# Merged adapter and gate setup projection, re-laid early scratch, and matrix-engine warm-up in the routed low-rank FFN kernel

A Trainium2 kernel in raw Bass, reviewed for correctness before it was run.

## The reference

~~~python
import numpy as np
import jax
import jax.numpy as jnp
def _softmax(x, axis=-1):
    return jax.nn.softmax(x, axis=axis)
def _gelu(x):
    return jax.nn.gelu(x, approximate=True)
def _silu(x):
    return jax.nn.silu(x)
def _sigmoid(x):
    return jax.nn.sigmoid(x)
def _layernorm(x, axis=-1, eps=1e-05):
    m = jnp.mean(x, axis=axis, keepdims=True)
    v = jnp.var(x, axis=axis, keepdims=True)
    return (x - m) / jnp.sqrt(v + eps)
def _scatter_add(tgt, idx, src, axis=0):
    return tgt.at[idx].add(src)
def _segment_sum(src, seg, n):
    return jax.ops.segment_sum(src, seg, n)
kernel_name = 'mk_adaln_ffn_d1_seqx_r2_61f93a'
def setup_inputs(seed: int=0):
    np.random.seed(seed)
    _w = jnp.asarray
    def _rec_inputs():
        import jax
        import jax.numpy as jnp
        _rk = jax.random.key(seed)
        x = -7.109e-05 + 0.9999 * jax.random.normal(jax.random.fold_in(_rk, 1), (8, 512, 2048), jnp.float32)
        _lenS = 512 - jax.random.randint(jax.random.fold_in(_rk, 7), (8,), 0, max(1, 512 // 4) + 1, jnp.int32)
        _lenS2 = 512 - jax.random.randint(jax.random.fold_in(_rk, 8), (8,), 0, max(1, 512 // 4) + 1, jnp.int32)
        itok_B_4_50 = jax.random.randint(jax.random.fold_in(_rk, 11), (8,), 4, 51, jnp.int32)
        return (x, itok_B_4_50)
    x, itok_B_4_50 = _rec_inputs()
    def _L0_cond_setup():
        import jax, jax.numpy as jnp
        import numpy as np
        RANK = 16
        ALPHA = 16.0
        SCALING = ALPHA / RANK
        key = jax.random.key(seed)
        k1, k2, k3, k4 = jax.random.split(key, 4)
        batch, n_tok, d_in, d_out, n_adapters, rank = (8, 1024, 2048, 2048, 64, RANK)
        x = jax.random.normal(k1, (batch, n_tok, d_in), dtype=jnp.float32)
        A = jax.random.normal(k2, (n_adapters, d_out, rank), dtype=jnp.float32) * 0.02
        B = jax.random.normal(k3, (n_adapters, rank, d_in), dtype=jnp.float32)
        adapter_ids = jax.random.randint(k4, (batch,), 0, n_adapters, dtype=jnp.int32)
        return {'x': x, 'A': A, 'B': B, 'adapter_ids': adapter_ids}
    _L0_cond_all = _L0_cond_setup()
    _L0_cond_in = {k: v for k, v in _L0_cond_all.items() if k in ('A', 'B')}
    del _L0_cond_all
    def _L0_ffn_setup():
        import jax, jax.numpy as jnp
        import numpy as np
        BATCH, TOK, DIM, OUT = (4, 1024, 2048, 2048)
        E, R, TOP_K = (8, 16, 2)
        SCALING = 16.0 / R
        key = jax.random.key(seed)
        ks = jax.random.split(key, 6)
        return {'x': jax.random.normal(ks[0], (BATCH, TOK, DIM), dtype=jnp.float32), 'W_base': jax.random.normal(ks[1], (OUT, DIM), dtype=jnp.float32) / np.sqrt(DIM), 'b_base': jax.random.normal(ks[2], (OUT,), dtype=jnp.float32) * 0.01, 'W_gate': jax.random.normal(ks[3], (E, DIM), dtype=jnp.float32) * 0.01, 'A': jax.random.normal(ks[4], (E, R, DIM), dtype=jnp.float32) / np.sqrt(DIM), 'B': jax.random.normal(ks[5], (OUT, OUT // OUT * R * 0 + R), dtype=jnp.float32)[None].repeat(E, 0) * 0.0 + jax.random.normal(ks[5], (E, OUT, R), dtype=jnp.float32) * 0.02}
    _L0_ffn_all = _L0_ffn_setup()
    _L0_ffn_in = {k: v for k, v in _L0_ffn_all.items() if k in ('W_base', 'b_base', 'W_gate', 'A', 'B')}
    del _L0_ffn_all
    return {'x': x, 'itok_B_4_50': itok_B_4_50, 'L0_cond_A': _L0_cond_in['A'], 'L0_cond_B': _L0_cond_in['B'], 'L0_ffn_W_base': _L0_ffn_in['W_base'], 'L0_ffn_b_base': _L0_ffn_in['b_base'], 'L0_ffn_W_gate': _L0_ffn_in['W_gate'], 'L0_ffn_A': _L0_ffn_in['A'], 'L0_ffn_B': _L0_ffn_in['B']}
def reference(x, itok_B_4_50, L0_cond_A, L0_cond_B, L0_ffn_W_base, L0_ffn_b_base, L0_ffn_W_gate, L0_ffn_A, L0_ffn_B):
    import jax
    import jax.numpy as jnp
    def _L0_cond_ref(x, A, B, adapter_ids):
        import jax, jax.numpy as jnp
        import numpy as np
        RANK = 16
        ALPHA = 16.0
        SCALING = ALPHA / RANK
        B_req = B[adapter_ids]
        A_req = A[adapter_ids]
        Bx = jnp.einsum('bni,bri->bnr', x, B_req)
        out = jnp.einsum('bnr,bor->bno', Bx, A_req)
        return out * SCALING
    def _L0_ffn_ref(x, W_base, b_base, W_gate, A, B):
        import jax, jax.numpy as jnp
        import numpy as np
        BATCH, TOK, DIM, OUT = (4, 1024, 2048, 2048)
        E, R, TOP_K = (8, 16, 2)
        SCALING = 16.0 / R
        result = jnp.einsum('bnd,od->bno', x, W_base) + b_base
        logits = jnp.einsum('bnd,ed->bne', x, W_gate)
        probs = jax.nn.softmax(logits.astype(jnp.float32), axis=-1)
        top_p, top_i = jax.lax.top_k(probs, TOP_K)
        top_p = top_p / jnp.sum(top_p, axis=-1, keepdims=True)
        top_p = top_p.astype(x.dtype)
        route_w = jnp.sum(jax.nn.one_hot(top_i, E, dtype=x.dtype) * top_p[..., None], axis=-2)
        h = jnp.einsum('bnd,erd->bner', x, A)
        hw = h * route_w[..., None]
        delta = jnp.einsum('bner,eor->bno', hw, B)
        return result + delta * SCALING
    x = x + _L0_ffn_ref(_L0_cond_ref(x, L0_cond_A, L0_cond_B, itok_B_4_50), L0_ffn_W_base, L0_ffn_b_base, L0_ffn_W_gate, L0_ffn_A, L0_ffn_B)
    return x
_drawn_inputs = setup_inputs
def setup_inputs(seed=0):
    import zlib
    import numpy as np
    out = dict(_drawn_inputs(seed))
    spreads = {}
    factors = {'L0_ffn_b_base': 8.0}
    for name, (base, spread) in spreads.items():
        noise = np.random.default_rng([zlib.crc32(name.encode()), seed]).standard_normal(out[name].shape)
        drawn = base * np.exp(spread * noise) if base else spread * noise
        out[name] = jnp.asarray(drawn.astype(out[name].dtype))
    for name, factor in factors.items():
        out[name] = (out[name] * factor).astype(out[name].dtype)
    return out
~~~

## The kernel before

This version passed the check below.

~~~python
from contextlib import ExitStack
import concourse.bass as bass
from concourse import mybir
F32 = mybir.dt.float32
BF16 = mybir.dt.bfloat16
I32 = mybir.dt.int32
ALU = mybir.AluOpType
ACT = mybir.ActivationFunctionType
AX_X = mybir.AxisListType.X
P = 128
BATCH, TOK, DIM = 8, 512, 2048
RANK = 16
EXPERTS = 8
CH = DIM // P
QUARTERS = 4
QW = DIM // QUARTERS
QC = CH // QUARTERS
SLOTS = 4
ROUNDS = BATCH // SLOTS
STRIPS = 4
SUB = TOK // P
OUT_BANKS = 4
PARTS = 3
HOLD = RANK + EXPERTS
QUAD = P // 4
SP_GATHERS, ACT_GATHERS = (0, 2, 4, 6, 7), (1, 3, 5)
A_STEPS = 2
G_STEPS = A_STEPS + QUARTERS
def place(b):
    return 2 * (b % SLOTS) + b // SLOTS
def adaln_ffn_kernel(nc, xT, ids, A, B, WT, bias, WgT, AeT, BeT, fold, spread, block8, rank_desc, ident, out):
    with ExitStack() as ctx:
        def sb(name, shape, dt):
            return ctx.enter_context(nc.sbuf_tensor(name, shape, dt))
        def ps(name, shape):
            return ctx.enter_context(nc.psum_tensor(name, shape, F32))
        def sem(name):
            return ctx.enter_context(nc.semaphore(name))
        x_sb = sb("x_sb", [P, SLOTS, CH, TOK], F32)
        w_ring = x_sb[:, SLOTS - 1, :, :].rearrange("p (s c) n -> p s c n", s=QUARTERS)
        aeT_sb = x_sb[:, SLOTS - 2, 0:QC, :].rearrange("p c n -> p (c n)").rearrange(
            "p (c n) -> p c n", c=CH)
        early = x_sb[:, SLOTS - 2, QC:3 * QC, :].rearrange("p c n -> p (c n)")
        a_raw = early[:, 0:DIM].rearrange("p (b c r) -> p b c r", b=BATCH, c=CH)
        own_sb = early[:, DIM:DIM + BATCH * P].rearrange("p (b k r) -> p b k r", b=BATCH, r=RANK)
        a_m1 = sb("a_m1", [P, DIM], F32)
        a_sb = a_m1[:, :].rearrange("p (c b r) -> p c b r", c=CH, b=BATCH)
        a_cols = a_m1[:, :].rearrange("p (c k) -> p c k", c=CH)
        m0_sb = sb("m0_sb", [P, DIM], F32)
        m_sb = [m0_sb, a_m1]
        b_raw = sb("b_raw", [P, SLOTS, CH, RANK], F32)
        b_sb = sb("b_sb", [P, SLOTS, CH, 2, RANK], F32)
        be_sb = sb("be_sb", [P, DIM], F32)
        wg_sb = sb("wg_sb", [P, CH, EXPERTS], F32)
        bias_sb = sb("bias_sb", [P, CH], F32)
        ids_sb = sb("ids_sb", [1, BATCH], I32)
        g_parts = sb("g_parts", [P, 2, PARTS, QW], BF16)
        g_rest = sb("g_rest", [P, 2, QW], F32)
        g_stack = sb("g_stack", [PARTS * QUAD, SLOTS, DIM], BF16)
        lg_sb = sb("lg_sb", [P, HOLD], F32)
        head_sb = sb("head_sb", [P, BATCH, HOLD], F32)
        h_sb = sb("h_sb", [P, BATCH, RANK], F32)
        hd_sb = sb("hd_sb", [P, 2, EXPERTS, RANK], F32)
        fold_sb = sb("fold_sb", [PARTS * QUAD, ROUNDS, P], BF16)
        fold_cur = sb("fold_cur", [PARTS * QUAD, P], BF16)
        block8_sb = sb("block8_sb", [P, EXPERTS, RANK], F32)
        desc_sb = sb("desc_sb", [P, SUB, EXPERTS], F32)
        ident_sb = sb("ident_sb", [P, P], F32)
        bx_sb = sb("bx_sb", [P, TOK], F32)
        z_sb = sb("z_sb", [P, SUB, EXPERTS, RANK], F32)
        zt_sb = sb("zt_sb", [P, 2, TOK], F32)
        e_a = sb("e_a", [P, SUB, EXPERTS], F32)
        e_b = sb("e_b", [P, SUB, EXPERTS], F32)
        e_c = sb("e_c", [P, SUB, EXPERTS], F32)
        e_d = sb("e_d", [P, SUB, EXPERTS], F32)
        col = sb("col", [P, 8, SUB], F32)
        out_ps = [ps(f"out_ps{i}", [P, TOK]) for i in range(OUT_BANKS)]
        m_ps = [ps(f"m_ps{i}", [P, QW]) for i in range(2)]
        bx_ps = ps("bx_ps", [P, TOK])
        tok_ps = ps("tok_ps", [P, TOK])
        hold_ps = tok_ps[:, 0:SUB * HOLD].rearrange("p (s h) -> p s h", s=SUB)
        head_ps = tok_ps[:, 0:BATCH * HOLD].rearrange("p (b h) -> p b h", b=BATCH)
        ids_loaded = sem("ids_loaded")
        a_loaded = sem("a_loaded")
        be_loaded = sem("be_loaded")
        ae_loaded = sem("ae_loaded")
        consts_loaded = sem("consts_loaded")
        ident_loaded = sem("ident_loaded")
        b_loaded = [sem(f"b_loaded{i}") for i in range(SLOTS)]
        a_packed = sem("a_packed")
        own_ready = sem("own_ready")
        b_ready = sem("b_ready")
        w_loaded = [sem(f"w_loaded{i}") for i in range(QUARTERS)]
        w_used = sem("w_used")
        x_loaded = [sem(f"x_loaded{i}") for i in range(SLOTS)]
        x_stored = [sem(f"x_stored{i}") for i in range(SLOTS)]
        h_done = sem("h_done")
        lg_done = sem("lg_done")
        head_done = sem("head_done")
        dve_early = sem("dve_early")
        g_part1 = sem("g_part1")
        g_part2 = sem("g_part2")
        g_part3 = sem("g_part3")
        act_stacked = sem("act_stacked")
        dve_stacked = sem("dve_stacked")
        hd_ready = sem("hd_ready")
        fold_ready = sem("fold_ready")
        bx_done = sem("bx_done")
        bx_ready = sem("bx_ready")
        hold_done = sem("hold_done")
        step = sem("step")
        shifted = sem("shifted")
        exp_ready = sem("exp_ready")
        z_ready = sem("z_ready")
        zt_done = sem("zt_done")
        zt_ready = sem("zt_ready")
        m_done = sem("m_done")
        m_ready = sem("m_ready")
        out_done = sem("out_done")
        out_ready = sem("out_ready")
        N_CONSTS = 6
        block = ctx.enter_context(nc.Block())
        def gather_a(eng, b, index):
            p = place(b)
            eng.dma_start(a_raw[:, p:p + 1, :, :], A[bass.ds(index, 1)].rearrange("a p c r -> p a c r")).then_inc(a_loaded, 16)
        def pack_a(c0, copy):
            return copy(a_sb[:, c0:c0 + QC, :, :], a_raw[:, :, c0:c0 + QC, :].rearrange("p b c r -> p c b r"))
        def stack_g(h, j, k, copy):
            for s in range(SLOTS):
                last = copy(g_stack[k * QUAD:(k + 1) * QUAD, s, bass.ds(h * (2 * QW) + j * QW, QW)],
                            g_parts[s * QUAD:(s + 1) * QUAD, j, k, :])
            return last
        @block.sync
        def _(sp):
            sp.dma_start(ids_sb[:, :], ids).then_inc(ids_loaded, 16)
            def load_w(q, s):
                sp.dma_start(w_ring[:, s, :, :], WT[q, s]).then_inc(w_loaded[s], 16)
            load_w(0, 0)
            sp.wait_ge(ids_loaded, 16)
            which = [None] * BATCH
            for b in SP_GATHERS:
                which[b] = sp.value_load(ids_sb[0:1, b:b + 1], min_val=0, max_val=A.shape[0] - 1)
                gather_a(sp, b, which[b])
            for s in range(1, QUARTERS):
                load_w(0, s)
            for b in ACT_GATHERS:
                which[b] = sp.value_load(ids_sb[0:1, b:b + 1], min_val=0, max_val=B.shape[0] - 1)
            def load_b(b, s):
                sp.dma_start(b_raw[:, s:s + 1, :, :], B[bass.ds(which[b], 1)].rearrange("a p c r -> p a c r")).then_inc(b_loaded[s], 16)
            def load_x(b, s, quarters=range(QUARTERS)):
                for q in quarters:
                    sp.dma_start(x_sb[:, s, q * QC:(q + 1) * QC, :], xT[b, q]).then_inc(x_loaded[s], 16)
            load_b(0, 0)
            with sp.Fori(1, QUARTERS) as q:
                for s in range(QUARTERS):
                    sp.wait_ge(w_used, q * QUARTERS + (s + 1 - QUARTERS))
                    sp.dma_start(w_ring[:, s, :, :], WT[bass.ds(q, 1), s].rearrange("a p c n -> p (a c) n")).then_inc(w_loaded[s], 16)
                sp.dma_start(x_sb[:, 0, bass.ds(q * QC - QC, QC), :],
                             xT[0, bass.ds(q - 1, 1)].rearrange("a p c n -> p (a c) n")).then_inc(x_loaded[0], 16)
            sp.dma_start(aeT_sb, AeT).then_inc(ae_loaded, 16)
            load_x(0, 0, [QUARTERS - 1])
            sp.dma_start(be_sb[:, :], BeT).then_inc(be_loaded, 16)
            load_b(1, 1)
            load_x(1, 1)
            sp.wait_ge(w_used, QUARTERS * QUARTERS)
            sp.wait_ge(head_done, 1)
            for s in range(2, SLOTS):
                load_b(s, s)
                load_x(s, s)
            def store(b, s, pieces=(QC,) * QUARTERS):
                c = 0
                for n in pieces:
                    sp.wait_ge(out_ready, b * CH + c + n)
                    sp.dma_start(out[b, c // QC, :, c % QC:c % QC + n, :], x_sb[:, s, c:c + n, :]).then_inc(x_stored[s], 16)
                    c += n
            for s in range(SLOTS):
                store(s, s)
                if s > 0:
                    sp.wait_ge(x_stored[s - 1], 16 * QUARTERS)
                    load_b(SLOTS + s - 1, s - 1)
                    load_x(SLOTS + s - 1, s - 1)
            sp.wait_ge(x_stored[SLOTS - 1], 16 * QUARTERS)
            load_b(BATCH - 1, SLOTS - 1)
            load_x(BATCH - 1, SLOTS - 1)
            for s in range(SLOTS - 1):
                store(SLOTS + s, s)
                sp.wait_ge(x_stored[s], ROUNDS * 16 * QUARTERS)
            last = (QC,) * (QUARTERS - 1) + (QC // 2,) + (1,) * (QC // 2)
            store(BATCH - 1, SLOTS - 1, last)
            sp.wait_ge(x_stored[SLOTS - 1], 16 * (QUARTERS + len(last)))
        @block.gpsimd
        def _(pool):
            def double_b(b):
                pool.wait_ge(b_loaded[b % SLOTS], 16 * (b // SLOTS + 1))
                if b >= SLOTS:
                    pool.wait_ge(bx_done, b - SLOTS + 1)
                pool.tensor_copy(b_sb[:, b % SLOTS, :, :, :],
                                 b_raw[:, b % SLOTS, :, :].unsqueeze(2).to_broadcast([P, CH, 2, RANK])).then_inc(b_ready, 1)
            for b in range(BATCH):
                double_b(b)
        @block.scalar
        def _(act):
            act.wait_ge(ids_loaded, 16)
            for b in ACT_GATHERS:
                gather_a(act, b, act.value_load(ids_sb[0:1, b:b + 1], min_val=0, max_val=A.shape[0] - 1))
            act.dma_start(ident_sb[:, :], ident).then_inc(ident_loaded, 16)
            act.dma_start(wg_sb[:, :, :], WgT).then_inc(consts_loaded, 16)
            act.dma_start(bias_sb[:, :], bias).then_inc(consts_loaded, 16)
            act.dma_start(fold_sb[:, :, :], fold).then_inc(consts_loaded, 16)
            act.dma_start(block8_sb[:, :, :], block8).then_inc(consts_loaded, 16)
            act.dma_start(desc_sb[:, :, :], rank_desc).then_inc(consts_loaded, 16)
            act.dma_start(lg_sb[:, 0:RANK], spread).then_inc(consts_loaded, 16)
            act.wait_ge(a_loaded, 16 * BATCH)
            for c0 in (QC, 3 * QC):
                pack_a(c0, lambda o, i: act.activation(o, i, ACT.Copy)).then_inc(a_packed, 1)
            with act.Fori(0, QUARTERS // 2) as h:
                for j in range(2):
                    act.wait_ge(w_used, h * (2 * QUARTERS) + (j + 1) * QUARTERS)
                    act.activation(g_parts[:, j, 0, :], m_ps[j][:, :], ACT.Copy).then_inc(g_part1, 1)
                    act.wait_ge(dve_early, h * 2 + (A_STEPS + j + 1))
                    act.activation(g_parts[:, j, 1, :], g_rest[:, j, :], ACT.Copy).then_inc(g_part2, 1)
                    act.wait_ge(g_part2, h * 2 + (j + 1))
                    for k in range(2):
                        stacked = stack_g(h, j, k, lambda o, i: act.activation(o, i, ACT.Copy))
                    stacked.then_inc(act_stacked, 1)
            def copy_m(g, s, q):
                act.wait_ge(m_done, g * (SLOTS * QUARTERS) + (s * QUARTERS + q + 1))
                if s >= 2:
                    act.wait_ge(out_done, g * (SLOTS * CH) + (s - 1) * CH)
                act.activation(m_sb[s % 2][:, q * QW:(q + 1) * QW], m_ps[q % 2][:, :], ACT.Copy).then_inc(m_ready, 1)
            with act.Fori(0, ROUNDS) as g:
                for s in range(SLOTS):
                    act.wait_ge(bx_done, g * SLOTS + (s + 1))
                    if s >= 1:
                        act.wait_ge(hold_done, g * SLOTS + s)
                    act.activation(bx_sb[:, :], bx_ps[:, :], ACT.Copy).then_inc(bx_ready, 1)
                    act.wait_ge(shifted, g * SLOTS + (s + 1))
                    act.activation(e_b[:, :, :], e_a[:, :, :], ACT.Exp).then_inc(exp_ready, 1)
                    for q in range(QUARTERS):
                        copy_m(g, s, q)
                    act.wait_ge(zt_done, g * SLOTS + (s + 1))
                    act.activation(zt_sb[:, s % 2, :], bx_ps[:, :], ACT.Copy).then_inc(zt_ready, 1)
        @block.vector
        def _(dve):
            dve.wait_ge(a_loaded, 16 * BATCH)
            for c0 in (0, 2 * QC):
                pack_a(c0, dve.tensor_copy).then_inc(dve_early, 1)
            dve.wait_ge(ident_loaded, 16)
            dve.tensor_copy(own_sb, ident_sb[:, :].rearrange("p (b r) -> p b r", b=BATCH).unsqueeze(2).to_broadcast(
                [P, BATCH, P // RANK, RANK])).then_inc(own_ready, 1)
            with dve.Fori(0, QUARTERS // 2) as h:
                for j in range(2):
                    dve.wait_ge(g_part1, h * 2 + (j + 1))
                    dve.tensor_tensor(g_rest[:, j, :], m_ps[j][:, :], g_parts[:, j, 0, :], ALU.subtract).then_inc(dve_early, 1)
                    dve.wait_ge(g_part2, h * 2 + (j + 1))
                    dve.tensor_tensor(g_parts[:, j, 2, :], g_rest[:, j, :], g_parts[:, j, 1, :], ALU.subtract).then_inc(g_part3, 1)
                    dve.wait_ge(g_part3, h * 2 + (j + 1))
                    stack_g(h, j, 2, dve.tensor_copy).then_inc(dve_stacked, 1)
            dve.wait_ge(lg_done, 1)
            dve.tensor_scalar(lg_sb[:, RANK:HOLD], tok_ps[:, 0:EXPERTS], 0.5, None, ALU.mult).then_inc(dve_early, 1)
            dve.wait_ge(h_done, 1)
            dve.tensor_copy(h_sb[:, :, :].rearrange("p b r -> p (b r)"), bx_ps[:, 0:P]).then_inc(dve_early, 1)
            dve.wait_ge(head_done, 1)
            dve.tensor_copy(head_sb[:, :, :], head_ps).then_inc(dve_early, 1)
            def wide(c):
                return col[:, c, :].unsqueeze(2).to_broadcast([P, SUB, EXPERTS])
            N_STEPS = 18
            def routing(g, s):
                count = [0]
                def then(ins):
                    count[0] += 1
                    ins.then_inc(step, 1)
                    dve.wait_ge(step, g * (SLOTS * N_STEPS) + (s * N_STEPS + count[0]))
                dve.wait_ge(hold_done, g * SLOTS + (s + 1))
                logits = hold_ps[:, :, RANK:HOLD]
                then(dve.tensor_reduce(col[:, 0, :], logits, AX_X, ALU.max))
                dve.tensor_tensor(e_a[:, :, :], logits, wide(0), ALU.subtract).then_inc(shifted, 1)
                dve.wait_ge(exp_ready, g * SLOTS + (s + 1))
                then(dve.tensor_reduce(col[:, 1, :], e_b[:, :, :], AX_X, ALU.add))
                then(dve.reciprocal(col[:, 6, :], col[:, 1, :]))
                then(dve.tensor_tensor(e_a[:, :, :], e_b[:, :, :], wide(6), ALU.mult))
                then(dve.tensor_reduce(col[:, 2, :], e_a[:, :, :], AX_X, ALU.max))
                then(dve.tensor_tensor(e_b[:, :, :], e_a[:, :, :], wide(2), ALU.is_equal))
                then(dve.tensor_tensor(e_c[:, :, :], e_b[:, :, :], desc_sb[:, :, :], ALU.mult))
                then(dve.tensor_reduce(col[:, 3, :], e_c[:, :, :], AX_X, ALU.max))
                then(dve.tensor_tensor(e_b[:, :, :], e_c[:, :, :], wide(3), ALU.is_equal))
                then(dve.scalar_tensor_tensor(out=e_c[:, :, :], in0=e_b[:, :, :], scalar=-2.0, in1=e_a[:, :, :],
                                              op0=ALU.mult, op1=ALU.add))
                then(dve.tensor_reduce(col[:, 4, :], e_c[:, :, :], AX_X, ALU.max))
                then(dve.tensor_tensor(e_d[:, :, :], e_c[:, :, :], wide(4), ALU.is_equal))
                then(dve.tensor_tensor(e_c[:, :, :], e_d[:, :, :], desc_sb[:, :, :], ALU.mult))
                then(dve.tensor_reduce(col[:, 5, :], e_c[:, :, :], AX_X, ALU.max))
                then(dve.tensor_tensor(e_d[:, :, :], e_c[:, :, :], wide(5), ALU.is_equal))
                dve.tensor_tensor(col[:, 6, :], col[:, 2, :], col[:, 4, :], ALU.add)
                then(dve.tensor_tensor(e_c[:, :, :], e_b[:, :, :], e_d[:, :, :], ALU.add))
                dve.reciprocal(col[:, 7, :], col[:, 6, :])
                then(dve.tensor_tensor(e_d[:, :, :], e_a[:, :, :], e_c[:, :, :], ALU.mult))
                then(dve.tensor_tensor(e_a[:, :, :], e_d[:, :, :], wide(7), ALU.mult))
                assert count[0] == N_STEPS
                if s >= 1:
                    dve.wait_ge(zt_done, g * SLOTS + s)
                for t in range(SUB):
                    dve.tensor_tensor(z_sb[:, t, :, :],
                                      hold_ps[:, t, 0:RANK].unsqueeze(1).to_broadcast([P, EXPERTS, RANK]),
                                      e_a[:, t, :].unsqueeze(2).to_broadcast([P, EXPERTS, RANK]), ALU.mult).then_inc(z_ready, 1)
            def diagonal(g, s):
                if s >= 2:
                    dve.wait_ge(m_done, g * (SLOTS * QUARTERS) + (s - 1) * QUARTERS)
                dve.tensor_tensor(hd_sb[:, s % 2, :, :], h_sb[:, bass.ds(g + 2 * s, 1), :].to_broadcast([P, EXPERTS, RANK]),
                                  block8_sb[:, :, :], ALU.mult).then_inc(hd_ready, 1)
            def finish(g, s, chunks):
                for c in chunks:
                    dve.wait_ge(out_done, g * (SLOTS * CH) + (s * CH + c + 1))
                    dve.scalar_tensor_tensor(out=x_sb[:, s, c, :], in0=out_ps[c % OUT_BANKS][:, :],
                                             scalar=bias_sb[:, c:c + 1], in1=x_sb[:, s, c, :],
                                             op0=ALU.add, op1=ALU.add).then_inc(out_ready, 1)
            dve.wait_ge(dve_early, G_STEPS + 3)
            dve.wait_ge(consts_loaded, 16 * N_CONSTS)
            with dve.Fori(0, ROUNDS) as g:
                dve.tensor_copy(fold_cur[:, :], fold_sb[:, bass.ds(g, 1), :].rearrange("p a k -> p (a k)")).then_inc(fold_ready, 1)
                diagonal(g, 0)
                routing(g, 0)
                for s in range(SLOTS):
                    last = s == SLOTS - 1
                    if not last:
                        diagonal(g, s + 1)
                    finish(g, s, range(0, 8))
                    if not last:
                        routing(g, s + 1)
                    finish(g, s, range(8, CH))
        @block.tensor
        def _(pe):
            with pe.Fori(0, QUARTERS // 2) as h:
                for j in range(2):
                    pe.wait_ge(dve_early, h * 2 + (j + A_STEPS - 1))
                    for s in range(QUARTERS):
                        pe.wait_ge(a_packed if s % 2 else dve_early, s // 2 + 1)
                        pe.wait_ge(w_loaded[s], h * 32 + 16 * (j + 1))
                        for i in range(QC):
                            c = s * QC + i
                            mm = pe.matmul(m_ps[j][:, :], a_cols[:, c, :], w_ring[:, s, i, :],
                                           start=(c == 0), stop=(c == CH - 1))
                        mm.then_inc(w_used, 1)
            pe.wait_ge(consts_loaded, 16 * N_CONSTS)
            for c in range(CH):
                mm = pe.matmul(tok_ps[:, 0:EXPERTS], a_cols[:, c, :], wg_sb[:, c, :], start=(c == 0), stop=(c == CH - 1))
            mm.then_inc(lg_done, 1)
            pe.wait_ge(ae_loaded, 16)
            for c in range(CH):
                mm = pe.matmul(bx_ps[:, 0:P], aeT_sb[:, c, :], a_cols[:, c, :], start=(c == 0), stop=(c == CH - 1))
            mm.then_inc(h_done, 1)
            pe.wait_ge(own_ready, 1)
            pe.wait_ge(dve_early, G_STEPS + 1)
            for b in range(BATCH):
                own = own_sb[:, b, :, :].rearrange("p k r -> p (k r)")
                mm = pe.matmul(head_ps[:, b, :], own, lg_sb[:, :], start=True, stop=True)
            mm.then_inc(head_done, 1)
            def multiply_b(g, s):
                pe.wait_ge(x_loaded[s], g * (16 * QUARTERS) + 16 * QUARTERS)
                pe.wait_ge(b_ready, g * SLOTS + (s + 1))
                if s >= 1:
                    pe.wait_ge(zt_ready, g * SLOTS + s)
                for c in range(CH):
                    j = c % STRIPS
                    own = b_sb[:, s, c, :, :].rearrange("p k r -> p (k r)")
                    mm = pe.matmul(bx_ps[32 * j:32 * (j + 1), :], own, x_sb[:, s, c, :],
                                   start=(c < STRIPS), stop=(c >= CH - STRIPS))
                mm.then_inc(bx_done, 1)
            def multiply_head(g, s):
                pe.wait_ge(bx_ready, g * SLOTS + (s + 1))
                if s >= 1:
                    pe.wait_ge(z_ready, g * (SLOTS * SUB) + s * SUB)
                for t in range(SUB):
                    mm = pe.matmul(hold_ps[:, t, :], bx_sb[:, t * P:(t + 1) * P],
                                   head_sb[:, bass.ds(g + 2 * s, 1), :].rearrange("p a h -> p (a h)"),
                                   start=True, stop=True)
                mm.then_inc(hold_done, 1)
            def multiply_m(g, s, quarters):
                for q in quarters:
                    if q == 0:
                        pe.wait_ge(hd_ready, g * SLOTS + (s + 1))
                    if s * QUARTERS + q >= 2:
                        pe.wait_ge(m_ready, g * (SLOTS * QUARTERS) + (s * QUARTERS + q - 1))
                    part = slice(q * QW, (q + 1) * QW)
                    pe.matmul(m_ps[q % 2][:, :], hd_sb[:, s % 2, :, :].rearrange("p e r -> p (e r)"), be_sb[:, part],
                              start=True, stop=False)
                    pe.matmul(m_ps[q % 2][:, :], fold_cur[:, :], g_stack[:, s, part],
                              start=False, stop=True).then_inc(m_done, 1)
            def turn_z(g, s):
                for t in range(SUB):
                    pe.wait_ge(z_ready, g * (SLOTS * SUB) + (s * SUB + t + 1))
                    mm = pe.transpose(bx_ps[:, t * P:(t + 1) * P], z_sb[:, t, :, :].rearrange("p e r -> p (e r)"),
                                      ident_sb[:, :])
                mm.then_inc(zt_done, 1)
            def multiply_out(g, s, chunks):
                for c in chunks:
                    if c == 0:
                        pe.wait_ge(zt_ready, g * SLOTS + (s + 1))
                    if c % QC == 0:
                        pe.wait_ge(m_ready, g * (SLOTS * QUARTERS) + (s * QUARTERS + c // QC + 1))
                    if s * CH + c >= OUT_BANKS:
                        pe.wait_ge(out_ready, g * (SLOTS * CH) + (s * CH + c + 1 - OUT_BANKS))
                    pe.matmul(out_ps[c % OUT_BANKS][:, :], m_sb[s % 2][:, c * P:(c + 1) * P], zt_sb[:, s % 2, :],
                              start=True, stop=True).then_inc(out_done, 1)
            pe.wait_ge(dve_early, G_STEPS + 2)
            with pe.Fori(0, ROUNDS) as g:
                multiply_b(g, 0)
                pe.wait_ge(dve_early, G_STEPS + 3)
                multiply_head(g, 0)
                pe.wait_ge(be_loaded, 16)
                pe.wait_ge(act_stacked, QUARTERS)
                pe.wait_ge(dve_stacked, QUARTERS)
                pe.wait_ge(fold_ready, g + 1)
                multiply_m(g, 0, range(QUARTERS))
                turn_z(g, 0)
                for s in range(SLOTS):
                    nxt = s + 1 < SLOTS
                    multiply_out(g, s, range(0, 4))
                    if nxt:
                        multiply_b(g, s + 1)
                    multiply_out(g, s, range(4, 8))
                    if nxt:
                        multiply_head(g, s + 1)
                        multiply_m(g, s + 1, range(0, 2))
                    multiply_out(g, s, range(8, 12))
                    if nxt:
                        multiply_m(g, s + 1, range(2, 4))
                        turn_z(g, s + 1)
                    multiply_out(g, s, range(12, 16))
def kernel(x, itok_B_4_50, L0_cond_A, L0_cond_B, L0_ffn_W_base, L0_ffn_b_base, L0_ffn_W_gate, L0_ffn_A, L0_ffn_B):
    import ml_dtypes
    import numpy as np
    import concourse.bacc as bacc
    from concourse.bass_utils import run_bass_kernel_spmd
    def lay(a):
        return np.ascontiguousarray(a)
    x, W = np.asarray(x), np.asarray(L0_ffn_W_base)
    eye, rank_eye = np.eye(P, dtype=np.float32), np.eye(RANK, dtype=np.float32)
    arrays = {
        "xT": lay(x.reshape(BATCH, TOK, QUARTERS, QC, P).transpose(0, 2, 4, 3, 1)),
        "ids": lay(np.asarray(itok_B_4_50).reshape(1, BATCH)),
        "A": lay(np.asarray(L0_cond_A).reshape(-1, P, CH, RANK)),
        "B": lay(np.asarray(L0_cond_B).reshape(-1, RANK, CH, P).transpose(0, 3, 2, 1)),
        "WT": lay(W.reshape(QUARTERS, QW, P, QUARTERS, QC).transpose(0, 3, 2, 4, 1)),
        "bias": lay(np.asarray(L0_ffn_b_base).reshape(CH, P).T),
        "WgT": lay(np.asarray(L0_ffn_W_gate).reshape(EXPERTS, P, CH).transpose(1, 2, 0)),
        "AeT": lay(np.asarray(L0_ffn_A).reshape(EXPERTS * RANK, P, CH).transpose(1, 2, 0)),
        "BeT": lay(np.asarray(L0_ffn_B).transpose(0, 2, 1).reshape(EXPERTS * RANK, DIM)),
        "fold": lay(np.tile(np.eye(QUAD, dtype=np.float32).reshape(QUAD, ROUNDS, 1, RANK), (PARTS, 1, EXPERTS, 1)).reshape(
            PARTS * QUAD, ROUNDS, P).astype(ml_dtypes.bfloat16)),
        "spread": lay(np.tile(rank_eye * 0.5, (BATCH, 1))),
        "block8": lay(np.kron(np.eye(EXPERTS, dtype=np.float32), np.ones((RANK, RANK), np.float32)).reshape(P, EXPERTS, RANK)),
        "rank_desc": lay(np.broadcast_to(np.arange(EXPERTS, 0, -1, dtype=np.float32), (P, SUB, EXPERTS))),
        "ident": eye,
    }
    nc = bacc.Bacc("TRN2", target_bir_lowering=False, num_devices=1)
    args = [nc.dram_tensor(name, a.shape, mybir.dt.from_np(a.dtype), kind="ExternalInput").ap()
            for name, a in arrays.items()]
    out = nc.dram_tensor("out", (BATCH, QUARTERS, P, QC, TOK), F32, kind="ExternalOutput").ap()
    adaln_ffn_kernel(nc, *args, out)
    r = run_bass_kernel_spmd(nc, [arrays], core_ids=[0])
    got = r.results[0]["out"].reshape(BATCH, QUARTERS, P, QC, TOK)
    return lay(got.transpose(0, 4, 1, 3, 2).reshape(BATCH, TOK, DIM))
~~~

## The change

The setup phase used to run two 16-step matmul chains over `a_cols`, one for the gate columns and one for the expert adapter columns. The change concatenates both weights into `EgT`, runs one 136-column chain, and restores the orientation `h_sb` needs with a single PE transpose. The scratch inside slot 2 of `x_sb` is laid out again for the wider operand. Five matmuls on a zeroed `z_sb` keep the matrix engine busy while the first loads arrive, and the wait on the constants moves from PE to VectorE.

~~~diff
--- before.py
+++ after.py
@@ -21,15 +21,17 @@
 SUB = TOK // P
 OUT_BANKS = 4
 PARTS = 3
 HOLD = RANK + EXPERTS
+EG = EXPERTS * RANK + EXPERTS
 QUAD = P // 4
 SP_GATHERS, ACT_GATHERS = (0, 2, 4, 6, 7), (1, 3, 5)
+WARM_UP = 5
 A_STEPS = 2
 G_STEPS = A_STEPS + QUARTERS
 def place(b):
     return 2 * (b % SLOTS) + b // SLOTS
-def adaln_ffn_kernel(nc, xT, ids, A, B, WT, bias, WgT, AeT, BeT, fold, spread, block8, rank_desc, ident, out):
+def adaln_ffn_kernel(nc, xT, ids, A, B, WT, bias, EgT, BeT, fold, spread, block8, rank_desc, ident, out):
     with ExitStack() as ctx:
         def sb(name, shape, dt):
             return ctx.enter_context(nc.sbuf_tensor(name, shape, dt))
         def ps(name, shape):
@@ -37,22 +39,21 @@
         def sem(name):
             return ctx.enter_context(nc.semaphore(name))
         x_sb = sb("x_sb", [P, SLOTS, CH, TOK], F32)
         w_ring = x_sb[:, SLOTS - 1, :, :].rearrange("p (s c) n -> p s c n", s=QUARTERS)
-        aeT_sb = x_sb[:, SLOTS - 2, 0:QC, :].rearrange("p c n -> p (c n)").rearrange(
-            "p (c n) -> p c n", c=CH)
-        early = x_sb[:, SLOTS - 2, QC:3 * QC, :].rearrange("p c n -> p (c n)")
+        early = x_sb[:, SLOTS - 2, :, :].rearrange("p c n -> p (c n)")
         a_raw = early[:, 0:DIM].rearrange("p (b c r) -> p b c r", b=BATCH, c=CH)
         own_sb = early[:, DIM:DIM + BATCH * P].rearrange("p (b k r) -> p b k r", b=BATCH, r=RANK)
+        ht_sb = early[:, DIM + BATCH * P:DIM + (BATCH + 1) * P]
+        eg_sb = early[:, 2 * DIM:2 * DIM + CH * EG].rearrange("p (c n) -> p c n", c=CH)
         a_m1 = sb("a_m1", [P, DIM], F32)
         a_sb = a_m1[:, :].rearrange("p (c b r) -> p c b r", c=CH, b=BATCH)
         a_cols = a_m1[:, :].rearrange("p (c k) -> p c k", c=CH)
         m0_sb = sb("m0_sb", [P, DIM], F32)
         m_sb = [m0_sb, a_m1]
         b_raw = sb("b_raw", [P, SLOTS, CH, RANK], F32)
         b_sb = sb("b_sb", [P, SLOTS, CH, 2, RANK], F32)
         be_sb = sb("be_sb", [P, DIM], F32)
-        wg_sb = sb("wg_sb", [P, CH, EXPERTS], F32)
         bias_sb = sb("bias_sb", [P, CH], F32)
         ids_sb = sb("ids_sb", [1, BATCH], I32)
         g_parts = sb("g_parts", [P, 2, PARTS, QW], BF16)
         g_rest = sb("g_rest", [P, 2, QW], F32)
@@ -77,14 +78,15 @@
         out_ps = [ps(f"out_ps{i}", [P, TOK]) for i in range(OUT_BANKS)]
         m_ps = [ps(f"m_ps{i}", [P, QW]) for i in range(2)]
         bx_ps = ps("bx_ps", [P, TOK])
         tok_ps = ps("tok_ps", [P, TOK])
+        hl_ps = tok_ps[:, 0:EG]
         hold_ps = tok_ps[:, 0:SUB * HOLD].rearrange("p (s h) -> p s h", s=SUB)
         head_ps = tok_ps[:, 0:BATCH * HOLD].rearrange("p (b h) -> p b h", b=BATCH)
         ids_loaded = sem("ids_loaded")
         a_loaded = sem("a_loaded")
         be_loaded = sem("be_loaded")
-        ae_loaded = sem("ae_loaded")
+        eg_loaded = sem("eg_loaded")
         consts_loaded = sem("consts_loaded")
         ident_loaded = sem("ident_loaded")
         b_loaded = [sem(f"b_loaded{i}") for i in range(SLOTS)]
         a_packed = sem("a_packed")
@@ -93,10 +95,11 @@
         w_loaded = [sem(f"w_loaded{i}") for i in range(QUARTERS)]
         w_used = sem("w_used")
         x_loaded = [sem(f"x_loaded{i}") for i in range(SLOTS)]
         x_stored = [sem(f"x_stored{i}") for i in range(SLOTS)]
-        h_done = sem("h_done")
-        lg_done = sem("lg_done")
+        hl_done = sem("hl_done")
+        h_turned = sem("h_turned")
+        zeroed = sem("zeroed")
         head_done = sem("head_done")
         dve_early = sem("dve_early")
         g_part1 = sem("g_part1")
         g_part2 = sem("g_part2")
@@ -117,9 +120,9 @@
         m_done = sem("m_done")
         m_ready = sem("m_ready")
         out_done = sem("out_done")
         out_ready = sem("out_ready")
-        N_CONSTS = 6
+        N_CONSTS = 5
         block = ctx.enter_context(nc.Block())
         def gather_a(eng, b, index):
             p = place(b)
             eng.dma_start(a_raw[:, p:p + 1, :, :], A[bass.ds(index, 1)].rearrange("a p c r -> p a c r")).then_inc(a_loaded, 16)
@@ -156,9 +159,9 @@
                     sp.wait_ge(w_used, q * QUARTERS + (s + 1 - QUARTERS))
                     sp.dma_start(w_ring[:, s, :, :], WT[bass.ds(q, 1), s].rearrange("a p c n -> p (a c) n")).then_inc(w_loaded[s], 16)
                 sp.dma_start(x_sb[:, 0, bass.ds(q * QC - QC, QC), :],
                              xT[0, bass.ds(q - 1, 1)].rearrange("a p c n -> p (a c) n")).then_inc(x_loaded[0], 16)
-            sp.dma_start(aeT_sb, AeT).then_inc(ae_loaded, 16)
+            sp.dma_start(eg_sb, EgT).then_inc(eg_loaded, 16)
             load_x(0, 0, [QUARTERS - 1])
             sp.dma_start(be_sb[:, :], BeT).then_inc(be_loaded, 16)
             load_b(1, 1)
             load_x(1, 1)
@@ -203,9 +206,8 @@
             act.wait_ge(ids_loaded, 16)
             for b in ACT_GATHERS:
                 gather_a(act, b, act.value_load(ids_sb[0:1, b:b + 1], min_val=0, max_val=A.shape[0] - 1))
             act.dma_start(ident_sb[:, :], ident).then_inc(ident_loaded, 16)
-            act.dma_start(wg_sb[:, :, :], WgT).then_inc(consts_loaded, 16)
             act.dma_start(bias_sb[:, :], bias).then_inc(consts_loaded, 16)
             act.dma_start(fold_sb[:, :, :], fold).then_inc(consts_loaded, 16)
             act.dma_start(block8_sb[:, :, :], block8).then_inc(consts_loaded, 16)
             act.dma_start(desc_sb[:, :, :], rank_desc).then_inc(consts_loaded, 16)
@@ -241,8 +243,9 @@
                     act.wait_ge(zt_done, g * SLOTS + (s + 1))
                     act.activation(zt_sb[:, s % 2, :], bx_ps[:, :], ACT.Copy).then_inc(zt_ready, 1)
         @block.vector
         def _(dve):
+            dve.memset(z_sb[:, :, :, :], 0.0).then_inc(zeroed, 1)
             dve.wait_ge(a_loaded, 16 * BATCH)
             for c0 in (0, 2 * QC):
                 pack_a(c0, dve.tensor_copy).then_inc(dve_early, 1)
             dve.wait_ge(ident_loaded, 16)
@@ -255,11 +258,13 @@
                     dve.wait_ge(g_part2, h * 2 + (j + 1))
                     dve.tensor_tensor(g_parts[:, j, 2, :], g_rest[:, j, :], g_parts[:, j, 1, :], ALU.subtract).then_inc(g_part3, 1)
                     dve.wait_ge(g_part3, h * 2 + (j + 1))
                     stack_g(h, j, 2, dve.tensor_copy).then_inc(dve_stacked, 1)
-            dve.wait_ge(lg_done, 1)
-            dve.tensor_scalar(lg_sb[:, RANK:HOLD], tok_ps[:, 0:EXPERTS], 0.5, None, ALU.mult).then_inc(dve_early, 1)
-            dve.wait_ge(h_done, 1)
+            dve.wait_ge(consts_loaded, 16 * N_CONSTS)
+            dve.wait_ge(hl_done, 1)
+            dve.tensor_scalar(lg_sb[:, RANK:HOLD], hl_ps[:, EG - EXPERTS:EG], 0.5, None, ALU.mult).then_inc(dve_early, 1)
+            dve.tensor_copy(ht_sb, hl_ps[:, 0:P]).then_inc(dve_early, 1)
+            dve.wait_ge(h_turned, 1)
             dve.tensor_copy(h_sb[:, :, :].rearrange("p b r -> p (b r)"), bx_ps[:, 0:P]).then_inc(dve_early, 1)
             dve.wait_ge(head_done, 1)
             dve.tensor_copy(head_sb[:, :, :], head_ps).then_inc(dve_early, 1)
             def wide(c):
@@ -314,9 +319,8 @@
                     dve.scalar_tensor_tensor(out=x_sb[:, s, c, :], in0=out_ps[c % OUT_BANKS][:, :],
                                              scalar=bias_sb[:, c:c + 1], in1=x_sb[:, s, c, :],
                                              op0=ALU.add, op1=ALU.add).then_inc(out_ready, 1)
             dve.wait_ge(dve_early, G_STEPS + 3)
-            dve.wait_ge(consts_loaded, 16 * N_CONSTS)
             with dve.Fori(0, ROUNDS) as g:
                 dve.tensor_copy(fold_cur[:, :], fold_sb[:, bass.ds(g, 1), :].rearrange("p a k -> p (a k)")).then_inc(fold_ready, 1)
                 diagonal(g, 0)
                 routing(g, 0)
@@ -329,8 +333,12 @@
                         routing(g, s + 1)
                     finish(g, s, range(8, CH))
         @block.tensor
         def _(pe):
+            pe.wait_ge(zeroed, 1)
+            warm = z_sb[:, :, :, :].rearrange("p t e r -> p (t e r)")
+            for n in range(WARM_UP):
+                pe.matmul(out_ps[0][:, :], warm[:, 0:P], warm, start=True, stop=True)
             with pe.Fori(0, QUARTERS // 2) as h:
                 for j in range(2):
                     pe.wait_ge(dve_early, h * 2 + (j + A_STEPS - 1))
                     for s in range(QUARTERS):
@@ -340,18 +348,15 @@
                             c = s * QC + i
                             mm = pe.matmul(m_ps[j][:, :], a_cols[:, c, :], w_ring[:, s, i, :],
                                            start=(c == 0), stop=(c == CH - 1))
                         mm.then_inc(w_used, 1)
-            pe.wait_ge(consts_loaded, 16 * N_CONSTS)
+            pe.wait_ge(eg_loaded, 16)
             for c in range(CH):
-                mm = pe.matmul(tok_ps[:, 0:EXPERTS], a_cols[:, c, :], wg_sb[:, c, :], start=(c == 0), stop=(c == CH - 1))
-            mm.then_inc(lg_done, 1)
-            pe.wait_ge(ae_loaded, 16)
-            for c in range(CH):
-                mm = pe.matmul(bx_ps[:, 0:P], aeT_sb[:, c, :], a_cols[:, c, :], start=(c == 0), stop=(c == CH - 1))
-            mm.then_inc(h_done, 1)
+                mm = pe.matmul(hl_ps, a_cols[:, c, :], eg_sb[:, c, :], start=(c == 0), stop=(c == CH - 1))
+            mm.then_inc(hl_done, 1)
+            pe.wait_ge(dve_early, G_STEPS + 2)
+            pe.transpose(bx_ps[:, 0:P], ht_sb, ident_sb[:, :]).then_inc(h_turned, 1)
             pe.wait_ge(own_ready, 1)
-            pe.wait_ge(dve_early, G_STEPS + 1)
             for b in range(BATCH):
                 own = own_sb[:, b, :, :].rearrange("p k r -> p (k r)")
                 mm = pe.matmul(head_ps[:, b, :], own, lg_sb[:, :], start=True, stop=True)
             mm.then_inc(head_done, 1)
@@ -401,12 +406,12 @@
                     if s * CH + c >= OUT_BANKS:
                         pe.wait_ge(out_ready, g * (SLOTS * CH) + (s * CH + c + 1 - OUT_BANKS))
                     pe.matmul(out_ps[c % OUT_BANKS][:, :], m_sb[s % 2][:, c * P:(c + 1) * P], zt_sb[:, s % 2, :],
                               start=True, stop=True).then_inc(out_done, 1)
-            pe.wait_ge(dve_early, G_STEPS + 2)
+            pe.wait_ge(dve_early, G_STEPS + 3)
             with pe.Fori(0, ROUNDS) as g:
                 multiply_b(g, 0)
-                pe.wait_ge(dve_early, G_STEPS + 3)
+                pe.wait_ge(dve_early, G_STEPS + 4)
                 multiply_head(g, 0)
                 pe.wait_ge(be_loaded, 16)
                 pe.wait_ge(act_stacked, QUARTERS)
                 pe.wait_ge(dve_stacked, QUARTERS)
@@ -442,10 +447,10 @@
         "A": lay(np.asarray(L0_cond_A).reshape(-1, P, CH, RANK)),
         "B": lay(np.asarray(L0_cond_B).reshape(-1, RANK, CH, P).transpose(0, 3, 2, 1)),
         "WT": lay(W.reshape(QUARTERS, QW, P, QUARTERS, QC).transpose(0, 3, 2, 4, 1)),
         "bias": lay(np.asarray(L0_ffn_b_base).reshape(CH, P).T),
-        "WgT": lay(np.asarray(L0_ffn_W_gate).reshape(EXPERTS, P, CH).transpose(1, 2, 0)),
-        "AeT": lay(np.asarray(L0_ffn_A).reshape(EXPERTS * RANK, P, CH).transpose(1, 2, 0)),
+        "EgT": lay(np.concatenate([np.asarray(L0_ffn_A).reshape(EXPERTS * RANK, P, CH),
+                                   np.asarray(L0_ffn_W_gate).reshape(EXPERTS, P, CH)]).transpose(1, 2, 0)),
         "BeT": lay(np.asarray(L0_ffn_B).transpose(0, 2, 1).reshape(EXPERTS * RANK, DIM)),
         "fold": lay(np.tile(np.eye(QUAD, dtype=np.float32).reshape(QUAD, ROUNDS, 1, RANK), (PARTS, 1, EXPERTS, 1)).reshape(
             PARTS * QUAD, ROUNDS, P).astype(ml_dtypes.bfloat16)),
         "spread": lay(np.tile(rank_eye * 0.5, (BATCH, 1))),
~~~

## The check

The check is the build for the chip, then a run in the instruction-level simulator with its race detector on. The run must end, and the outputs must be finite and agree with the reference within bounds. The ways it can end:

A. it passes
B. a data race: two accesses to the same memory (SBUF, PSUM or DRAM) that nothing orders, a PSUM bank conflict among them
C. a semaphore race: a wait that different increments can meet, or an increment or clear that is not ordered with a wait and can change what the wait sees
D. deadlock or hang: instructions wait on each other for ever, whether the build finds the cycle, the simulator stops, or the run times out
E. NaN or inf turns up in an output or on the way
F. wrong values: finite, but they differ from the reference by more than the check allows
G. a read of memory that was never written or still holds another tile's data, or an access out of bounds
H. the build refuses the kernel: no space, an operand or instruction that the hardware rules do not allow, or a check of the builder such as low-precision accumulation
I. the chip stops the program with an error

## The review, before the run

**Early scratch in slot 2.** `early` now spans 16·512 = 8192 floats.
- `a_raw` takes 0..2047, `own_sb` 2048..3071, `ht_sb` 3072..3199 and `eg_sb` 4096..6271 (16·136 = 2176). Nothing overlaps and nothing leaves the slot.
- x overwrites the slot only after `sp.wait_ge(head_done, 1)`. PE raises that after waiting on `eg_loaded`, `own_ready`, `a_packed` and `dve_early` at 8, so every reader and writer of the scratch is behind it.

**`dve_early` count.** There are two packs and four `g_rest` steps, so G_STEPS = 6. Then `lg_sb` makes 7, `ht_sb` 8, `h_sb` 9 and `head_sb` 10.
- The transpose waits for 8. That covers `ht_sb` and `lg_sb`, and both VectorE reads of `hl_ps`, before `head_ps` overwrites the same `tok_ps` bank.
- PE enters its round loop at 9, when `bx_ps` has been read, and runs `multiply_head` at 10, when `head_ps` has been read.

**Least trusted place.** VectorE keeps `dve.wait_ge(dve_early, G_STEPS + 3)`, which used to cover the last early step and now stops one short.
- Value 9 covers the `h_sb` copy, which `diagonal` reads. `head_sb` is read only by PE, and PE waits for 10.
- All increments come from one in-order engine, so 9 cannot be met without the `h_sb` copy. The old PE waits at 7 and 8 already tolerated a later VectorE increment arriving early.
- The next VectorE read of `tok_ps` waits on `hold_done`, which follows 10.

**Constants.** `wg_sb` is gone, leaving bias, fold, block8, desc and spread. That is 5·16 = 80, matching `N_CONSTS = 5`.
- PE no longer waits on them, and the only one it reads directly is the spread part of `lg_sb`. VectorE waits on `consts_loaded` before the increments to 7 and 8, and PE waits for 8, so the order is transitive.
- The transpose reads `ident_sb` before PE's own `own_ready` wait. VectorE waited on `ident_loaded` long before reaching 8, so this is ordered too.

**Warm-up.** `dve.memset(z_sb[:, :, :, :], 0.0)` fills 4·8·16 = 512 floats on all partitions. PE waits on `zeroed`, so no NaN is read.
- The five products go to `out_ps[0]`, which has no reader until `multiply_out` restarts it with `start=True` on the same engine.
- `routing` rewrites `z_sb` after `hold_done`, which PE raises after the warm-up reads, so the WAR is closed.

**PSUM banks.** The eight banks are unchanged. `hl_ps` is 136 fp32, within one bank.
- While VectorE reads `tok_ps` for `lg_sb` and `ht_sb`, PE waits for 8. While it reads `bx_ps` for `h_sb`, PE writes `tok_ps`. While it reads `head_ps`, PE may write only `bx_ps`. No bank has two engines at once.
- The Trainium skill's PSUM page says a starting matmul clears written bits and not data, so the eight one-shot `head_ps` groups stay intact, as before.

**Deadlock.** The chain `hl_done` → 8 → `h_turned` → 9 runs one way. `head_done` does not depend on 9. `zeroed` comes from VectorE's first instruction, and the constant DMAs depend on nothing later.

**Layout and numerics.** `EgT` is [P, CH, 136] with d = p·16 + c, matching `A`.
- The chain gives rows (b, r), with columns (e, r) and then the gate at 128..135. The slice `hl_ps[:, EG - EXPERTS:EG]` takes exactly the gate columns.
- The fp32 transpose gives rows (e, r) and columns (b, r), the old `h_sb` layout. Gate operands and their accumulation order over c are unchanged, so routing does not move.

**Build.** Argument order and dictionary order agree, and no name that was removed is still used. SBUF is about 203 KiB per partition and shrinks by 512 bytes. `a_m1` is overwritten by ScalarE only after a later `m_done`, behind the last `a_cols` read.

Chances: A 93%, B 2%, C 1%, D 1%, E 0.5%, F 1%, G 0.5%, H 1%, I 0%.

Forecast: A

## The result

The version passed the check.

## Why

The pass agrees with the code. No earlier try and no run with a part left out is shown, so the "slip" cases below are reasoned from the code and marked not run.

**The renumbered counter.** `dve_early` gains one step. Two packs and four `g_rest` steps make G_STEPS = 6. The `lg_sb` scaling then makes 7, the `ht_sb` copy 8, the `h_sb` copy 9 and the `head_sb` copy 10.

- PE waits for G_STEPS + 2 = 8 before `pe.transpose(bx_ps[:, 0:P], ht_sb, ident_sb[:, :])`. By then VectorE has finished both reads of `hl_ps`, so the later `head_ps` writes to the same `tok_ps` bank are safe too. A wait for 7 would have left `ht_sb` unordered with its reader (not run).
- PE waits for 9 before the first `multiply_b`, which writes `bx_ps`. Left at the old G_STEPS + 2, it would have let PE write that bank while VectorE copied `h_sb` out of it (not run).
- PE waits for 10 before `multiply_head`, which reads `head_sb`. Left at 9, it could have passed before the `head_sb` copy (not run).
- VectorE's own wait stays at G_STEPS + 3. The number is unchanged, but it now means the `h_sb` copy, which is what `diagonal` reads. Only PE reads `head_sb`, so VectorE does not need 10.

**The constants.** Removing the `wg_sb` load leaves five increments of 16, and `N_CONSTS = 5` asks for 80. With 6, VectorE would have waited for 96 and stopped for good (not run). PE lost its direct wait, but VectorE waits on `consts_loaded` before it makes 7 and 8, and PE needs 8 before the head products read `lg_sb`. In the same way, VectorE's `ident_loaded` wait comes before 8, so it covers the transpose's read of `ident_sb`.

**The scratch in slot 2.** The float ranges are 0..2047 for `a_raw`, 2048..3071 for `own_sb`, 3072..3199 for `ht_sb` and 4096..6271 for `eg_sb`, inside 8192. The x load into that slot follows `sp.wait_ge(head_done, 1)`. PE raises `head_done` after its waits on `eg_loaded`, `own_ready`, both pack counters and 8, and after its own reads of the scratch.

**The layout.** The merged chain gives rows (b, r), with 128 adapter columns and then 8 gate columns. `hl_ps[:, EG - EXPERTS:EG]` takes the gate, and the transpose restores rows (e, r) for `h_sb`. `EgT` uses d = p·16 + c, as `A` does. Concatenating gate first would have put wrong columns in both slices and given wrong values (not run). The 136 fp32 columns fit one bank.

**The warm-up.** `z_sb` is zeroed in full, 4·8·16 = 512 floats per partition, and PE waits on `zeroed`. Without the memset and the wait on `zeroed` the products would read unwritten memory (not run). `out_ps[0]` has no reader before PE restarts it with `start=True`. `routing` writes `z_sb` again only behind `hold_done`, which PE raises after the warm-up.

**Not settled.** The pass does not show how much numerical margin remains, nor whether the merged chain or the warm-up saves time.

## On a chip

The simulator pass leaves open whether the five zero products bring any speed: the Trainium skill's page on TensorE says the clock is released by about 3.4 µs of sustained activity and gated again after idle gaps, and no timing is shown. It is also not shown on a chip that the engines stay apart on `tok_ps` and `bx_ps`, though the waits in the code order those accesses.

## The review in hindsight

The forecast was right. The deciding step was numbering the new `dve_early` increments 7 to 10 and matching each wait to the buffer it guards, instead of assuming that every constant had to move up by one. It named the unchanged VectorE wait as the least trusted place and closed it with "`head_sb` is read only by PE, and PE waits for 10", which is what the code shows.

It also followed two orders through VectorE's increments, that of the constants, on which PE no longer waits for itself, and that of the identity, which PE now reads before its `own_ready` wait, and it laid out the scratch ranges in floats. No step in it is contradicted by the code. The 1 to 2 percent left on the race and hang letters fits a change that renumbers a shared counter.

## What to carry to other kernels

When a change adds a step to a counting semaphore, number all increments again and ask of every wait, edited or not, which buffer it must cover. A constant left alone can be right if its meaning has moved to the step its reader needs.

When a wait is taken off one engine, find the other engine's wait and increment that carry the order in its place. When a load is removed, recount the increments that a wait expects.
